# A change to a kernel

A Trainium2 kernel in raw Bass. Each change is traced through the code before it is run; then its result is given, and at the end why.

## The inputs

From the reference program:

~~~python
kernel_name = 'mk_xattn_seq_d1_seqx_r2_f32fa6'
~~~

The reference program's inputs, by name, type and shape:

~~~text
x: float32 [2, 2048, 640]
ctx_768: float32 [2, 128, 384]
L0_xattn_Wq: float32 [640, 640]
L0_xattn_Wk: float32 [384, 640]
L0_xattn_Wv: float32 [384, 640]
L0_xattn_Wq_ca: float32 [4, 640]
L0_xattn_Wk_ca: float32 [384, 640]
L0_xattn_Wv_ca: float32 [384, 640]
L0_xattn_Wout: float32 [640, 640]
L0_xattn_b_out: float32 [640]
~~~

## The kernel

This version passes the check below. Parts that the changes do not touch are left out, as marked.

~~~python
import numpy as np
import concourse.bass as bass
from concourse import mybir
from contextlib import ExitStack
F32, F32R = mybir.dt.float32, mybir.dt.float32r
ALU, ACT, AX = mybir.AluOpType, mybir.ActivationFunctionType, mybir.AxisListType
P = 128
B, S, H = 2, 2048, 640
NH, D = 8, 80
CAD = 384
NT = 4
NK = P - NT
SCALE = float(D) ** -0.5
TILES = S // P
KT = H // P
CT = CAD // P
SETS, R = 2, 4
BANK = 512
SLOTS = 32
HALF = H // 2
GROUPS = TILES // 2
G2 = 2 * P
YW = (NT - 1) * NH
YC = 2 * YW + 1
# ... lines 25 to 27 left out
QUADS = SETS * TILES
EW = R * CAD
E_BUFS, HI_BUFS, LO_BUFS = 3, 3, 2
X_BUFS = 3
UNITS = 2 * CT
# ... lines 33 to 39 stand in the diff
def head_pieces():
    return [[(h, max(h * D, j * P) - j * P, min((h + 1) * D, (j + 1) * P) - j * P) for h in range(NH)
             if h * D < (j + 1) * P and (h + 1) * D > j * P] for j in range(KT)]
def head_strips(pieces):
    before = [max([h * D - j * P for j in range(KT) for p in pieces[j] if p[0] == h] + [0]) for h in range(NH)]
    after = [max(P - D - (h * D - j * P) for j in range(KT) for p in pieces[j] if p[0] == h) for h in range(NH)]
    at = [before[0]]
# ... lines 47 to 65 left out
def s_at(j, h):
    k = 1 + h // 3 if h < 6 else 0
    at = mm_at(j, k)[0] + (YW * len(y_left(k - 1, j)) if k else 0)
    return at + (h % 3 if k else h - 6) * NK
def part_order():
    last = [(TILES - 2, 0), (TILES - 2, 1), (TILES - 1, 0), (TILES - 2, 2), (TILES - 1, 1), (TILES - 1, 2)]
# ... lines 72 to 80 stand in the diff
    with ctx:
        def sb(name, shape, dt=F32):
            return ctx.enter_context(nc.sbuf_tensor(name, shape, dt))
        def sem(name):
            return ctx.enter_context(nc.semaphore(name))
        ident = sb("ident", [P, P])
# ... lines 87 to 93 stand in the diff
        with nc.sbuf_tensor("wo_in", [P, KT, H], F32) as wo_in:
            pass
        wo_lo = sb("wo_lo", [P, KT, H], F32R)
# ... lines 97 to 103 stand in the diff
              nc.sbuf_tensor("ns0", [P, 2, CAD], F32) as ns0):
            pass
        mm_lo = sb("mm_lo", [P, MMW], F32R)
        xin = sb("xin", [P, X_BUFS, H])
        ctxT = sb("ctxT", [P, CT, B, P])
        with nc.sbuf_tensor("kT", [P, NH, B * P], F32) as kT:
            pass
        ex = sb("ex", [P, 2, NH, P])
# ... lines 112 to 125 left out
        rinv = sb("rinv", [P, 2, NH])
        rl = sb("rl", [P, CT, NH])
        s2 = sb("s2", [P, CT * NH, NT])
        m2 = sb("m2", [P, CT * NH])
        l2 = sb("l2", [P, CT * NH])
        r2 = sb("r2", [P, CT * NH])
        with nc.sbuf_tensor("xTr", [P, H], F32) as xTr:
# ... lines 133 to 142 stand in the diff
        with (nc.sbuf_tensor("xT_used", [P, H], F32), nc.sbuf_tensor("tmp", [P, YW, NH, 2], F32) as tmp,
              nc.sbuf_tensor("tmp_rest", [P, H - 2 * NH * YW + H], F32), nc.sbuf_tensor("bias", [P, H], F32) as bias):
            pass
        xT_hi = sb("xT_hi", [P, 2, KT, P], F32R)
        xT_lo = sb("xT_lo", [P, 2, KT, P], F32R)
        with nc.sbuf_tensor("wqT", [P, NH, H], F32) as wqT:
            with nc.sbuf_tensor("raw1", [P, KT * SETS, R, P], F32) as raw1:
                pass
            with (nc.sbuf_tensor("wk_in", [P, 2, CT, H], F32) as wk_in,
                  nc.sbuf_tensor("wq_in", [P, KT, H], F32) as wq_in, nc.sbuf_tensor("wqca_in", [NT, H], F32) as wqca_in,
                  nc.sbuf_tensor("v_ca", [B * NT, H], F32) as v_ca):
# ... lines 154 to 160 stand in the diff
        aTs = sb("aTs", [P, SETS, R, CAD], F32R)
        PS = ctx.enter_context(nc.psum_tensor("PS", [P, 8, BANK], F32))
        def flat(first, banks=2):
            return PS[:, first:first + banks, :].rearrange("p b n -> p (b n)")
        PARTS = part_order()
        PART_AT = {part: n for n, part in enumerate(PARTS)}
# ... lines 167 to 170 left out
        def s_ps(T, h):
            k = 1 + h // 3 if h < 6 else 0
            at = (2 * YW + h % 3 * NK) if k else (h - 6) * NK
# ... lines 174 to 176 left out
        def y_ps(T, k):
            at = slot(T, k) * BANK
# ... lines 179 to 181 left out
        def y_to(i, k, lo):
            at = lo * (YW + 1)
# ... lines 184 to 194 left out
        def mm_two(half, j, h):
            at, step = s_at(j, h), s_at(j, h + 1) - s_at(j, h)
            return half[:, at:at + 2 * step].rearrange("p (r k) -> p r k", r=2)[:, :, 0:NK]
        def mm_heads(half, j, k):
            at = s_at(j, (6, 0, 3)[k])
# ... lines 200 to 203 left out
        def y_runs(j):
            runs = []
            for k in range(2):
                at, w = mm_at(j, k + 1)
                if y_left(k, j):
                    runs.append((at, y_left(k, j)))
                if y_right(k, j):
                    runs.append((at + w - YW * len(y_right(k, j)), y_right(k, j)))
            return runs
        YRUNS = [(j, at, hs) for j in range(KT) for at, hs in y_runs(j)]
        def strip(half, j, h):
# ... lines 215 to 223 stand in the diff
            return 2 * (1 - i) if i < OWN else 2 * (i % 2)
        def ns_of(s):
            return (ns0, ns1)[s]
        def x_use(b, phase, i):
            return (2 * b + phase) * TILES + i
        def x_slot(u):
            return xin[:, u % X_BUFS, :]
        def x_loads(u):
# ... lines 232 to 237 stand in the diff
                                                            sem("wout_loaded"))
        wq_in_s = [sem("wq_loaded0"), sem("wq_loaded1")]
        bias_in = sem("bias_loaded")
        wca_ps, wca_made, ctxT_ps, ctxT_made, caT_made = sem("wca_ps"), sem("wca_made"), sem("ctxT_ps"), sem("ctxT_made"), sem("caT_made")
        kT_ps, kT_made, wqT_ps, wqT_made = sem("kT_ps"), sem("kT_made"), sem("wqT_ps"), sem("wqT_made")
        raw_ps, raw1_made, mmh_made, mml_made, ca0_made = sem("raw_ps"), sem("raw1_made"), sem("mmh_made"), sem("mml_made"), sem("ca0_made")
        v_ps, v_made, vca_in = sem("v_ps"), sem("v_made"), sem("vca_in")
        vsh_made, vsl_made, woh_made, wo_made = sem("vsh_made"), sem("vsl_made"), sem("woh_made"), sem("wo_made")
# ... lines 246 to 250 left out
        rinv_made, norm_made = sem("rinv_made"), sem("norm_made")
        ex_out, ex_in = [sem("ex_out0"), sem("ex_out1")], [sem("ex_in0"), sem("ex_in1")]
        ones_made, aTm_zero, aTm_ps, aTm_made, ash_made, as_made = (sem("ones_made"), sem("aTm_zero"), sem("aTm_ps"), sem("aTm_made"),
                                                                    sem("ash_made"), sem("as_made"))
        mx_ps, mx_made, m14_made, mraw_made, asm_made = sem("mx_ps"), sem("mx_made"), sem("m14_made"), sem("mraw_made"), sem("asm_made")
        rowmask_zero, rowmask_made = sem("rowmask_zero"), sem("rowmask_made")
        aT_ps, aTa_made, aTd_made = sem("aT_ps"), sem("aTa_made"), sem("aTd_made")
        sT_ps, e_made, eha_made, ehd_made, elo_made, pv_done = (sem("sT_ps"), sem("e_made"), sem("eha_made"), sem("ehd_made"),
                                                                sem("elo_made"), sem("pv_done"))
        acc_done, ehalf_made = sem("acc_done"), sem("ehalf_made")
        nsa_made, nsd_made, nT_ps, rl_made, tmp_made, s2_made = (sem("nsa_made"), sem("nsd_made"), sem("nT_ps"), sem("rl_made"),
# ... lines 262 to 270 stand in the diff
        stored = [sem("stored0"), sem("stored1")]
        block = ctx.enter_context(nc.Block())
        x_rows = x.rearrange("b s n -> (b s) n")
        out_rows = out.rearrange("b s n -> (b s) n")
        @block.sync
        def _(sp):
            def load_x(u):
# ... lines 278 to 281 left out
                blocks = x_rows[row:row + P, :].rearrange("(i t) (j q k) -> q t j i k", i=4, j=KT, q=4)
# ... lines 283 to 307 left out
            for b in range(B):
# ... lines 309 to 317 left out
                sp.wait_ge(exp_made, 3 * (b + 1) * TILES)
                sp.dma_start(ex_kept[b, TILES - 1], ex[:, (TILES - 1) % 2].rearrange("p h k -> p (h k)")).then_inc(ex_out[(TILES - 1) % 2], 16)
                def load_ex(i):
                    sp.dma_start(ex[:, i % 2].rearrange("p h k -> p (h k)"), ex_kept[b, i]).then_inc(ex_in[i % 2], 16)
                for u in range(2):
                    sp.wait_ge(ex_out[u], (b + 1) * TILES // 2 * 16)
                for u in range(2):
# ... lines 325 to 356 stand in the diff
            nc.gpsimd.memset(ident[:, :], 0.0).then_inc(ident0, 1)
            nc.gpsimd.memset(headmask[:, :, :], 1.0).then_inc(ident0, 1)
            pool.wait_ge(ident0, 3)
            nc.gpsimd.affine_select(out=ident[:, :], in_=ident[:, :], compare_op=ALU.not_equal, fill=1.0, base=0,
                                    pattern=[[-1, P]], channel_multiplier=1).then_inc(ident_made, 1)
            nc.gpsimd.affine_select(out=headmask[:, :, :], in_=headmask[:, :, :], compare_op=ALU.is_ge, fill=0.0, base=0,
                                    pattern=[[P, KT], [-D, NH]], channel_multiplier=1).then_inc(ident0, 1)
            pool.wait_ge(ident0, 4)
            nc.gpsimd.affine_select(out=headmask[:, :, :], in_=headmask[:, :, :], compare_op=ALU.is_gt, fill=0.0, base=D,
# ... lines 366 to 381 stand in the diff
                view = one[:, 0:1]
                for a in range(axes):
                    view = view.unsqueeze(2)
                return view.broadcast_to(shape)
            def g_columns(b):
                nc.gpsimd.tensor_tensor(mm_g(mm_hi), wca[:, :, :, :].rearrange("p j h t -> p j (h t)"), ones([P, KT, NH * NT], 1),
                                        ALU.mult).then_inc(mmgh_made, 1)
# ... lines 389 to 416 left out
            def normalise(b, i):
                T = b * TILES + i
                pool.wait_ge(rinv_made, T + 1)
                nc.gpsimd.tensor_tensor(ex[:, i % 2, :, 0:NK], ex[:, i % 2, :, 0:NK],
                                        rinv[:, i % 2, :].unsqueeze(2).broadcast_to([P, NH, NK]), ALU.mult).then_inc(norm_made, 1)
# ... lines 422 to 433 left out
            pool.wait_ge(vca_in, B * 16)
            z_rows = ybuf[:, :, :, :].rearrange("p i (m t) d -> p i m t d", t=3)
            nc.gpsimd.memset(z_rows[:, :, :, 0, :].bitcast(F32), 0.0).then_inc(z_made, 1)
            nc.gpsimd.memset(aTs[:, 0].bitcast(F32), 0.0).then_inc(aTs_zero, 1)
            for b in range(B):
                normalise(b, 0)
                if b:
# ... lines 441 to 451 stand in the diff
                normalise(b, 2)
                if b == 0:
                    for j in range(KT):
                        pool.wait_ge(woh_made, j + 1)
                        nc.gpsimd.tensor_tensor(wo_lo[:, j, :], wo_in[:, j, :], wo_hi[:, j, :].bitcast(F32), ALU.subtract).then_inc(wo_made, 1)
# ... lines 457 to 484 stand in the diff
        @block.scalar
        def _(act):
            def first_keys(b):
                act.wait_ge(aTm_ps, b + 1)
                act.wait_ge(aTm_zero, b + 1)
                for r in range(R):
                    nc.scalar.activation(aTm[r * SLOTS:r * SLOTS + 16, r, :], PS[r * SLOTS:r * SLOTS + 16, 7 if b else 2, 0:CAD],
                                         ACT.Copy).then_inc(aTm_made, 1)
# ... lines 493 to 496 left out
            for m in range(4 * KT):
                j, h = m // 4, 2 * (m % 4)
                act.wait_ge(raw_ps, m + 1)
                ps = PS[:, m % 8, :].rearrange("p (r b k) -> p r b k", r=2, b=B)
                nc.scalar.activation(mm_two(mm_hi, j, h), ps[:, :, 0, 0:NK], ACT.Copy).then_inc(mmh_made, 1)
                nc.scalar.activation(raw1[:, m // 2, 2 * (m % 2):2 * (m % 2) + 2, :], ps[:, :, 1, :], ACT.Copy).then_inc(raw1_made, 1)
            for b in range(B):
# ... lines 504 to 561 left out
                def quad_exps(p):
# ... lines 563 to 569 left out
                    if p % 2:
                        if p >= HI_BUFS:
                            act.wait_ge(pv_done, N - HI_BUFS + 1)
                        nc.scalar.activation(e_hi[:, p % HI_BUFS, :], flat(sT_bank(p), 3), ACT.Exp, scale=SCALE).then_inc(eha_made, 1)
                def take(s):
                    act.wait_ge(acc_done, b * SETS + s + 1)
                    nc.scalar.activation(ns_of(s)[0:2 * YC, 0, :], PS[0:2 * YC, 6, 0:CAD], ACT.Copy).then_inc(nsa_made, 1)
# ... lines 577 to 596 stand in the diff
                def oT(g):
                    if g:
                        act.wait_ge(out_ps, b * TILES + 2 * g)
# ... lines 600 to 605 stand in the diff
                    nc.scalar.activation(e2[:, g0:g1, :], e2[:, g0:g1, :], ACT.Exp, scale=-1.0).then_inc(e2_made, 1)
                def next_high(n):
                    j, k = n // 3, n % 3
# ... lines 609 to 621 stand in the diff
                    if b + 1 < B:
                        if g == 1:
                            act.wait_ge(raw_in, 3 * KT * 16)
                        for n in range(max(0, 2 * g - 2), 3 * KT if g + 1 == GROUPS else 2 * g):
                            next_high(n)
        @block.vector
        def _(dve):
# ... lines 629 to 672 left out
            for b in range(B):
                def x_blocks(b, i):
                    u = x_use(b, 0, i)
                    if b + i:
                        dve.wait_ge(xTl_made, b * TILES + i)
                    dve.wait_ge(x_in[u % X_BUFS], x_loads(u))
                    nc.vector.transpose(xTr[:, :], x_slot(u)).then_inc(xTr_made, 1)
# ... lines 680 to 820 left out
                def heads_sum(c):
                    ps = PS[:, 5 + c, 0:NH * YC].rearrange("p (h d) -> p h d", h=NH)
                    dve.wait_ge(nT_ps, CT * b + c + 1)
                    nc.vector.reciprocal(rl[:, c, :], ps[:, :, YW]).then_inc(rl_made, 1)
                    dve.wait_ge(rl_made, CT * b + c + 1)
                    for half in range(2):
                        last = nc.vector.tensor_tensor(tmp[:, :, :, half].rearrange("p d h -> p h d"), ps[:, :, half * (YW + 1):half * (YW + 1) + YW],
                                                       rl[:, c, :].unsqueeze(2).broadcast_to([P, NH, YW]), ALU.mult)
                    last.then_inc(tmp_made, 1)
                    dve.wait_ge(tmp_made, CT * b + c + 1)
                    nc.vector.tensor_reduce(s2[:, c * NH:(c + 1) * NH, 1:NT],
                                            tmp[:, :, :, :].rearrange("p (q t) h a -> p q t (h a)", t=NT - 1), AX.X, ALU.add).then_inc(s2_made, 1)
                def soft2(n):
                    g0, g1 = ((0, NH), (NH, CT * NH))[n]
                    dve.wait_ge(s2_made, CT * b + (1, CT)[n])
                    nc.vector.tensor_reduce(m2[:, g0:g1], s2[:, g0:g1, :], AX.X, ALU.min).then_inc(m2_made, 1)
                    dve.wait_ge(m2_made, 2 * b + n + 1)
                    nc.vector.tensor_tensor(e2[:, g0:g1, :], s2[:, g0:g1, :], m2[:, g0:g1].unsqueeze(2).broadcast_to([P, g1 - g0, NT]), ALU.subtract)\
                        .then_inc(s2d_made, 1)
                def probs2(n):
                    g0, g1 = ((0, NH), (NH, CT * NH))[n]
                    dve.wait_ge(e2_made, 2 * b + n + 1)
                    nc.vector.tensor_reduce(l2[:, g0:g1], e2[:, g0:g1, :], AX.X, ALU.add).then_inc(l2_made, 1)
# ... lines 844 to 855 stand in the diff
                        dve.wait_ge(oTh_made, (b * GROUPS + g) * KT + j + 1)
                        nc.vector.tensor_tensor(oT_lo[:, j, :], PS[:, oT_bank(g, j), 0:G2], oT_hi[:, j, :].bitcast(F32), ALU.subtract)\
                            .then_inc(oTl_made, 1)
                def add_x(i):
                    T, u = b * TILES + i, i % 2
                    x = x_slot(x_use(b, 1, i))
                    dve.wait_ge(out_ps, T + 1)
                    dve.wait_ge(xbias, T + 1)
                    if T >= 2:
                        dve.wait_ge(stored[u], (b * GROUPS + i // 2) * 16)
                    nc.vector.tensor_tensor(res[:, u, :].rearrange("p (f n) -> p f n", f=2), PS[:, out_bank(i):out_bank(i) + 2, 0:HALF],
                                            x.rearrange("p (f n) -> p f n", f=2), ALU.add).then_inc(res_made, 1)
# ... lines 868 to 872 left out
                def next_xT():
                    dve.wait_ge(xTr_made, (b + 1) * TILES + 1)
                    dve.wait_ge(xTh_made, (b + 1) * TILES + 1)
                    nc.vector.tensor_tensor(xT_lo[:, 0].rearrange("p k n -> p (k n)"), xTr[:, :],
                                            xT_hi[:, 0].bitcast(F32).rearrange("p k n -> p (k n)"), ALU.subtract).then_inc(xTl_made, 1)
                pT(0)
                take(1)
                pT(1)
# ... lines 881 to 911 stand in the diff
            pe.wait_ge(ident_made, 1)
            pe.wait_ge(ctx_in_s, 16)
            for c in range(CT):
                for b in range(B):
                    last = nc.tensor.transpose(PS[:, 4 + c, b * P:(b + 1) * P], ctx_tok[:, b, c * P:(c + 1) * P], ident[:, :])
                last.then_inc(ctxT_ps, 1)
            def kT_part(h, w, t0, t1):
                ps = PS[0:D, 4 + h // 2, h % 2 * B * P:(h % 2 + 1) * B * P].rearrange("p (b n) -> p b n", b=B)
# ... lines 920 to 928 left out
            for c in range(CT):
                pe.wait_ge(wk_in_s[c], 16)
                for h in range(NH):
                    if c == 0 and h % 2 == 0 and h < 6:
                        pe.wait_ge(ctxT_made, h // 2 + 1)
                    ps = PS[0:D, 4 + h // 2, h % 2 * B * P:(h % 2 + 1) * B * P].rearrange("p (b n) -> p b n", b=B)
# ... lines 935 to 972 left out
            for b in range(B):
# ... lines 974 to 1065 left out
                def sT(p):
# ... lines 1067 to 1077 left out
                    for r in range(R):
# ... lines 1079 to 1085 left out
                        while at < (r + 1) * CAD:
# ... lines 1087 to 1089 left out
                            at = to
                    last.then_inc(sT_ps, 1)
                def pv(p):
# ... lines 1093 to 1121 left out
                    last.then_inc(pv_done, 1)
                def nT(c):
                    for n in range(2 * SETS):
# ... lines 1125 to 1151 stand in the diff
                for p in range(QUADS):
                    if p + 2 < QUADS:
                        sT(p + 2)
                    else:
                        pT(p + 2 - QUADS)
                    pv(p)
                def own_heads():
                    passes = ((vs_hi, pT_hi), (vs_lo, pT_hi), (vs_hi, pT_lo))
                    for n, (vv, pp) in enumerate(passes):
                        if n == 0:
                            pe.wait_ge(vsl_made, (b + 1) * NH)
# ... lines 1163 to 1173 stand in the diff
                                pe.wait_ge(nsa_made, SETS * (b + 1))
                                pe.wait_ge(nsd_made, SETS * (b + 1))
                                nT(0)
# ... lines 1177 to 1183 stand in the diff
                            skip_group_check=True).then_inc(oT_ps, 1)
                def heads_T(g):
                    pe.wait_ge(pTl_made, b * TILES + 2 * g + 2)
                    for j in range(KT):
# ... lines 1188 to 1200 stand in the diff
                        pe.wait_ge(res_made, T if g == 1 and u == 0 else T - 1)
                    else:
                        pe.wait_ge(oTl_made, (b * GROUPS) * KT + (1, KT)[u])
                    for j in range(KT):
                        pe.wait_ge(oTl_made, (b * GROUPS + g) * KT + j + 1)
                        for n, (l, rr) in enumerate(((oT_hi, wo_hi), (oT_hi, wo_lo), (oT_lo, wo_hi))):
                            for f in range(2):
                                last = mul(PS[:, out_bank(2 * g + u) + f, 0:HALF], l[:, j, u * P:(u + 1) * P], rr[:, j, f * HALF:(f + 1) * HALF],
# ... lines 1209 to 1234 stand in the diff
        'L0_xattn_Wout', 'L0_xattn_b_out']
def kernel(**inputs):
    import concourse.bacc as bacc
# ... lines 1238 to 1248 left out
~~~

## The check

Each version is built for the chip and then run in the instruction-level simulator with its race detector on. The run must end, and the outputs must be finite and agree with the reference within bounds. A version can fail by a data race, a semaphore race, a deadlock, NaN or inf, wrong values, a read of memory that it has not written, or a refusal by the build. The simulator fills memory that was never written with NaN and refuses most reads of bytes that still belong to an earlier tile.

## Change 1, to the kernel above

~~~diff
--- before.py
+++ after.py
@@ -33,7 +33,8 @@
 UNITS_B = TILES * UNITS
 V_BANK = (6, 2, 6)
 OWN = 2
-EARLY = 5
+CHUNKS = ((2, 4), (4, 8), (8, 12), (12, 16))
+KEEP = 11
 HERE = 3
 LEFT = ({0: (0, 1), 1: (1,)}, {1: (2, 3), 2: (3,)})
 RIGHT = ({2: (4,), 3: (4, 5)}, {3: (6,), 4: (6, 7)})
@@ -72,9 +73,8 @@
     return [(i, k) for i in range(TILES - 2) for k in range(3)] + last
 def build(nc, x, ctx_in, wq, wk, wv, wqca, wkca, wvca, wout, bout, out):
     pairs = gather_pairs()
-    assert pairs[:EARLY] == [(i, 0) for i in range(EARLY)]
-    early = [n for n, (i, c) in enumerate(pairs) if OWN <= i < EARLY]
-    late = [n for n, (i, c) in enumerate(pairs) if i >= EARLY]
+    assert pairs[:CHUNKS[0][1]] == [(i, 0) for i in range(CHUNKS[0][1])]
+    chunk_pairs = [[n for n, (i, c) in enumerate(pairs) if i0 <= i < i1] for i0, i1 in CHUNKS]
     pieces = head_pieces()
     strip_at, strip_w = head_strips(pieces)
     ctx = ExitStack()
@@ -87,7 +87,9 @@
         one = sb("one", [P, 1])
         headmask = sb("headmask", [P, KT, NH])
         wca = sb("wca", [P, KT, NH, NT])
-        sel = sb("sel", [P, len(pairs), P])
+        with nc.sbuf_tensor("sel_f", [P, len(pairs), P], F32) as sel_f:
+            pass
+        sel = sb("sel", [P, len(pairs), P], F32R)
         with nc.sbuf_tensor("wv_in", [P, 2, CT, H], F32) as wv_in:
             pass
         wo_hi = sb("wo_hi", [P, KT, H], F32R)
@@ -97,7 +99,7 @@
         v_tok = sb("v_tok", [P, B, H])
         vs_hi = sb("vs_hi", [P, strip_w], F32R)
         vs_lo = sb("vs_lo", [P, strip_w], F32R)
-        with nc.sbuf_tensor("e_hi", [P, HI_BUFS, EW], F32R) as e_hi, nc.sbuf_tensor("vcab", [NH * NT, H], F32) as vcab:
+        with nc.sbuf_tensor("e_hi", [P, HI_BUFS, EW], F32R) as e_hi, nc.sbuf_tensor("vcab", [3 * NH * NT, H], F32R) as vcab:
             pass
         mm_hi = sb("mm_hi", [P, MMW], F32R)
         with (nc.sbuf_tensor("e_lo", [P, LO_BUFS, EW], F32R) as e_lo, nc.sbuf_tensor("e2nd", [P, EW], F32) as e2nd,
@@ -133,10 +135,11 @@
             pass
         e2 = sb("e2", [P, CT * NH, NT])
         p2 = sb("p2", [P, CT, NH * NT])
-        p2x = sb("p2x", [P, TILES, NH * NT])
+        p2s = sb("p2s", [P, CT, 3, NH * NT], F32R)
+        p2c = sb("p2c", [NH * NT, BANK])
         with nc.sbuf_tensor("ctx_tok", [P, B, CAD], F32) as ctx_tok:
             pass
-        with (nc.sbuf_tensor("ns1", [P, 2, CAD], F32) as ns1, nc.sbuf_tensor("p2T", [NH * NT, G2], F32) as p2T,
+        with (nc.sbuf_tensor("ns1", [P, 2, CAD], F32) as ns1, nc.sbuf_tensor("p2T", [3 * NH * NT, G2], F32R) as p2T,
               nc.sbuf_tensor("e01", [P, 2, EW], F32) as e01):
             pass
         aTm = sb("aTm", [P, R, CAD], F32R)
@@ -154,7 +157,7 @@
                 pass
         with (nc.sbuf_tensor("pT_hi", [P, NH, G2], F32R) as pT_hi, nc.sbuf_tensor("pT_lo", [P, NH, G2], F32R) as pT_lo,
               nc.sbuf_tensor("oT_hi", [P, KT, G2], F32R) as oT_hi, nc.sbuf_tensor("oT_lo", [P, KT, G2], F32R) as oT_lo,
-              nc.sbuf_tensor("res", [P, 2, H], F32) as res):
+              nc.sbuf_tensor("res", [P, 2, H], F32) as res, nc.sbuf_tensor("exT", [P, NH, G2], F32) as exT):
             pass
         gT = sb("gT", [P, SETS, S], F32R)
         ybuf = sb("ybuf", [P, TILES, 3 * NH // 2, YC], F32R)
@@ -215,9 +218,9 @@
             at = strip_at[h] - (h * D - j * P)
             return half[:, at:at + P]
         def pT_ps_of(i):
-            return flat((0, 2)[i]) if i < OWN else flat(4)
-        def pT_rows(i):
-            return NK if i < OWN else P
+            return flat((0, 2)[i])
+        def last_ex():
+            return e01[:, 0, 0:NH * P]
         def oT_bank(g, j):
             return (4, 0, 1, 6, 7)[j] if g == 0 else 6 + j % 2
         def out_bank(i):
@@ -232,6 +235,7 @@
             return sum(16 if v // TILES % 2 else 64 for v in range(u % X_BUFS, u + 1, X_BUFS))
         raw_kept = nc.dram_tensor("raw_kept", (P, KT * NH, P), F32, kind="Internal").ap()
         ex_kept = nc.dram_tensor("ex_kept", (B, TILES, P, NH * P), F32, kind="Internal").ap()
+        p2_kept = nc.dram_tensor("p2_kept", (B, NH * NT, S), F32, kind="Internal").ap()
         ident0, ident_made, mask_made, sel_made, vs_zero = sem("ident0"), sem("ident_made"), sem("mask_made"), sem("sel_made"), sem("vs_zero")
         dve_zero, ex_zero, aTs_zero = sem("dve_zero"), sem("ex_zero"), sem("aTs_zero")
         wqca_in_s, ctx_in_s, wk_in_s, wkca_in_s, wv_in_s, wout_in_s = (sem("wqca_loaded"), sem("ctx_loaded"), [sem("wk_loaded0"), sem("wk_loaded1"), sem("wk_loaded2")], sem("wkca_loaded"), sem("wv_loaded"),
@@ -262,9 +266,11 @@
                                                                  sem("tmp_made"), sem("s2_made"))
         m2_made, s2d_made, e2_made, l2_made, r2_made, p2_made = (sem("m2_made"), sem("s2d_made"), sem("e2_made"), sem("l2_made"),
                                                                  sem("r2_made"), sem("p2_made"))
-        p2x_ps, p2x_made, px_made = sem("p2x_ps"), sem("p2x_made"), sem("px_made")
+        p2h_made, p2l_made, sel_r = sem("p2h_made"), sem("p2l_made"), sem("sel_r")
+        p2c_ps, p2c_made, p2c_out, image_in, exT_made = sem("p2c_ps"), sem("p2c_made"), sem("p2c_out"), sem("image_in"), sem("exT_made")
+        last_in, last_out = sem("last_in"), sem("last_out")
         raw_out, raw_in, ca1_made, z_made = sem("raw_out"), sem("raw_in"), sem("ca1_made"), sem("z_made")
-        vcab_zero, vcab_in, p2T_made = sem("vcab_zero"), sem("vcab_in"), sem("p2T_made")
+        vcab_zero, vcab_loaded, p2T_made = sem("vcab_zero"), sem("vcab_loaded"), sem("p2T_made")
         pT_ps, pTh_made, pTl_made = sem("pT_ps"), sem("pTh_made"), sem("pTl_made")
         oT_ps, oTh_made, oTl_made = sem("oT_ps"), sem("oTh_made"), sem("oTl_made")
         out_ps, xbias, res_made = sem("out_ps"), sem("xbias"), sem("res_made")
@@ -325,32 +331,63 @@
                     load_ex(u)
                 sp.wait_ge(vca_in, B * 16)
                 sp.wait_ge(vcab_zero, b + 1)
-                for h in range(NH):
-                    sp.dma_start(vcab[h * NT:(h + 1) * NT, h * D:(h + 1) * D], v_tok[NK:P, b, h * D:(h + 1) * D]).then_inc(vcab_in, 16)
-                sp.wait_ge(pT_ps, b * TILES + 1)
-                load_ex(2)
-                sp.wait_ge(pv_done, (b + 1) * QUADS)
-                sp.dma_start(bias[:, :], bout.partition_broadcast(P)).then_inc(bias_in, 16)
-                sp.wait_ge(pT_ps, b * TILES + 2)
-                load_ex(3)
-                for i in range(TILES):
-                    T = b * TILES + i
-                    if i + 4 < TILES:
-                        sp.wait_ge(pT_ps, T + 3)
-                        load_ex(i + 4)
+                sp.wait_ge(vsl_made, (b + 1) * NH)
+                for m, half in enumerate((vs_hi, vs_hi, vs_lo)):
+                    for h in range(NH):
+                        sp.dma_start(vcab[(m * NH + h) * NT:(m * NH + h + 1) * NT, h * D:(h + 1) * D].bitcast(F32),
+                                     half[NK:P, strip_at[h]:strip_at[h] + D].bitcast(F32)).then_inc(vcab_loaded, 16)
+                def load_blocks(i):
+                    for q in range(4):
+                        sp.dma_start(ex[q * 32:(q + 1) * 32, i % 2].rearrange("t h (i k) -> t h i k", i=4),
+                                     ex_kept[b, i].rearrange("(i t) (h q k) -> q t h i k", i=4, h=NH, q=4)[q]).then_inc(ex_in[i % 2], 16)
+                def image_rows(g):
+                    n = next(n for n, (i0, i1) in enumerate(CHUNKS) if i0 <= 2 * g < i1)
+                    sp.wait_ge(p2c_out, (b * len(CHUNKS) + n + 1) * 16)
+                    sp.wait_ge(exT_made, b * (TILES - OWN) + 2 * g)
+                    sp.dma_start(exT[NK:P, :, :], p2_kept[b, :, g * G2:(g + 1) * G2].rearrange("(h t) n -> t h n", t=NT)).then_inc(image_in, 16)
+                def keep_image(n):
+                    i0, i1 = CHUNKS[n]
+                    sp.wait_ge(p2c_made, b * len(CHUNKS) + n + 1)
+                    sp.dma_start(p2_kept[b, :, i0 * P:i1 * P], p2c[:, 0:(i1 - i0) * P]).then_inc(p2c_out, 16)
+                def store(i):
+                    T = b * TILES + i
                     sp.wait_ge(res_made, T + 1)
                     sp.dma_start(out_rows[T * P:(T + 1) * P, :], res[:, i % 2, :]).then_inc(stored[i % 2], 16)
                     if i + X_BUFS < TILES or b + 1 < B:
                         load_x(x_use(b, 1, i) + X_BUFS)
-                    if i == 0 and b + 1 < B:
+                for i in range(OWN):
+                    sp.wait_ge(pT_ps, OWN * b + i + 1)
+                    load_blocks(OWN + i)
+                sp.wait_ge(elo_made, (b + 1) * QUADS)
+                sp.dma_start(last_ex(), ex_kept[b, TILES - 1]).then_inc(last_in, 16)
+                sp.dma_start(bias[:, :], bout.partition_broadcast(P)).then_inc(bias_in, 16)
+                keep_image(0)
+                sp.wait_ge(norm_made, (b + 1) * TILES)
+                sp.dma_start(ex_kept[b, TILES - 1], last_ex()).then_inc(last_out, 16)
+                image_rows(1)
+                for g in range(GROUPS):
+                    if g + 2 < GROUPS:
+                        if 2 * g + 6 == TILES:
+                            sp.wait_ge(last_out, (b + 1) * 16)
+                        load_blocks(2 * g + 4)
+                        load_blocks(2 * g + 5)
+                    store(2 * g)
+                    if g == 0 and b + 1 < B:
                         sp.wait_ge(raw_out, KT * 16)
                         sp.wait_ge(nT_ps, CT * (b + 1))
                         for j in range(KT):
                             for k, (h0, h1) in enumerate(((6, 8), (0, 3), (3, 6))):
                                 sp.dma_start(mm_heads(mm_lo, j, k).bitcast(F32), raw_kept[:, j * NH + h0:j * NH + h1, 0:NK]).then_inc(raw_in, 16)
+                    store(2 * g + 1)
+                    if g + 1 < GROUPS - 1:
+                        if g < len(CHUNKS) - 1:
+                            keep_image(g + 1)
+                        image_rows(g + 2)
             for u in range(2):
                 sp.wait_ge(stored[u], B * TILES // 2 * 16)
                 sp.wait_ge(ex_out[u], B * TILES // 2 * 16)
+            sp.wait_ge(last_out, B * 16)
+            sp.wait_ge(p2c_out, B * len(CHUNKS) * 16)
         @block.gpsimd
         def _(pool):
             nc.gpsimd.memset(one[:, :], 1.0).then_inc(ident0, 1)
@@ -366,16 +403,16 @@
                                     pattern=[[-P, KT], [D, NH]], channel_multiplier=-1).then_inc(mask_made, 1)
             for half in (vs_hi, vs_lo):
                 nc.gpsimd.memset(half[:, :].bitcast(F32), 0.0).then_inc(vs_zero, 1)
-            nc.gpsimd.memset(sel[:, :, :], 1.0).then_inc(sel_made, 1)
+            nc.gpsimd.memset(sel_f[:, :, :], 1.0).then_inc(sel_made, 1)
             pool.wait_ge(sel_made, 1)
             for n, (i, c) in enumerate(pairs):
                 base = (CAD - 1) * P * i - (S - 1) * P * c
-                nc.gpsimd.affine_select(out=sel[:, n, :], in_=sel[:, n, :], compare_op=ALU.is_ge, fill=0.0, base=base,
+                nc.gpsimd.affine_select(out=sel_f[:, n, :], in_=sel_f[:, n, :], compare_op=ALU.is_ge, fill=0.0, base=base,
                                         pattern=[[CAD - 1, P]], channel_multiplier=-(S - 1)).then_inc(sel_made, 1)
             pool.wait_ge(sel_made, 1 + len(pairs))
             for n, (i, c) in enumerate(pairs):
                 base = (CAD - 1) * P * i - (S - 1) * P * c
-                nc.gpsimd.affine_select(out=sel[:, n, :], in_=sel[:, n, :], compare_op=ALU.is_gt, fill=0.0,
+                nc.gpsimd.affine_select(out=sel_f[:, n, :], in_=sel_f[:, n, :], compare_op=ALU.is_gt, fill=0.0,
                                         base=(S - 1) - base, pattern=[[-(CAD - 1), P]],
                                         channel_multiplier=S - 1).then_inc(sel_made, 1)
             def ones(shape, axes):
@@ -441,11 +478,13 @@
                     pool.wait_ge(oT_ps, b * GROUPS * KT)
                     for u in range(2):
                         pool.wait_ge(stored[u], b * GROUPS * 16)
-                    nc.gpsimd.memset(z_rows[:, 0:TILES // 2, :, 0, :].bitcast(F32), 0.0).then_inc(z_made, 1)
+                    nc.gpsimd.memset(z_rows[:, 0:KEEP, :, 0, :].bitcast(F32), 0.0).then_inc(z_made, 1)
                 pool.wait_ge(vs_zero, 2)
                 value_strips(b)
                 normalise(b, 1)
                 if b == 0:
+                    pool.wait_ge(sel_made, 1 + 2 * len(pairs))
+                    nc.gpsimd.tensor_tensor(sel[:, :, :], sel_f[:, :, :], ones([P, len(pairs), P], 1), ALU.mult).then_inc(sel_r, 1)
                     pool.wait_ge(wout_in_s, 16)
                     for j in range(KT):
                         nc.gpsimd.tensor_tensor(wo_hi[:, j, :], wo_in[:, j, :], ones([P, H], 0), ALU.mult).then_inc(woh_made, 1)
@@ -457,28 +496,19 @@
                 for i in range(3, TILES - 1):
                     normalise(b, i)
                 pool.wait_ge(sc_ps, 3 * (b + 1) * TILES)
-                nc.gpsimd.memset(vcab[:, :], 0.0).then_inc(vcab_zero, 1)
-                def gathered(i):
-                    T = b * TILES + i
-                    pool.wait_ge(ex_in[i % 2], (b * GROUPS + i // 2 + 1) * 16)
-                    if i + 1 == TILES:
-                        normalise(b, i)
-                        pool.wait_ge(norm_made, (b + 1) * TILES)
-                    pool.wait_ge(p2x_made, 2 * b + (1 if i < EARLY else 2))
-                    nc.gpsimd.tensor_tensor(ex[:, i % 2, :, NK:P], p2x[:, i, :].rearrange("p (h t) -> p h t", h=NH), ones([P, NH, NT], 1),
-                                            ALU.mult).then_inc(px_made, 1)
+                nc.gpsimd.memset(vcab[:, :].bitcast(F32), 0.0).then_inc(vcab_zero, 1)
                 def add_bias(i):
                     u = x_use(b, 1, i)
                     pool.wait_ge(x_in[u % X_BUFS], x_loads(u))
                     nc.gpsimd.tensor_tensor(x_slot(u), x_slot(u), bias[:, :], ALU.add).then_inc(xbias, 1)
-                for i in range(OWN, 4):
-                    gathered(i)
+                pool.wait_ge(last_in, (b + 1) * 16)
+                pool.wait_ge(rinv_made, (b + 1) * TILES)
+                nc.gpsimd.tensor_tensor(last_ex().rearrange("p (h k) -> p h k", h=NH)[:, :, 0:NK], last_ex().rearrange("p (h k) -> p h k", h=NH)[:, :, 0:NK],
+                                        rinv[:, (TILES - 1) % 2, :].unsqueeze(2).broadcast_to([P, NH, NK]), ALU.mult).then_inc(norm_made, 1)
                 pool.wait_ge(bias_in, (b + 1) * 16)
                 pool.wait_ge(oT_ps, (b * GROUPS + 1) * KT)
                 for i in range(TILES):
                     add_bias(i)
-                    if i + 4 < TILES:
-                        gathered(i + 4)
                     if b == 0 and i == 3:
                         g_columns(1)
                         y_columns(1)
@@ -577,20 +607,24 @@
                 for p in range(QUADS):
                     quad_exps(p)
                 def pT(i):
-                    T, n = b * TILES + i, pT_rows(i)
-                    act.wait_ge(pT_ps, T + 1)
-                    if i >= 2:
+                    T = b * TILES + i
+                    if i < OWN:
+                        act.wait_ge(pT_ps, OWN * b + i + 1)
+                        nc.scalar.activation(pT_hi[0:NK, :, i % 2 * P:(i % 2 + 1) * P], pT_ps_of(i)[0:NK].rearrange("p (h n) -> p h n", h=NH),
+                                             ACT.Copy).then_inc(pTh_made, 1)
+                    else:
+                        act.wait_ge(image_in, (b * (GROUPS - 1) + i // 2) * 16)
                         act.wait_ge(oT_ps, (b * GROUPS + i // 2) * KT)
-                    nc.scalar.activation(pT_hi[0:n, :, i % 2 * P:(i % 2 + 1) * P], pT_ps_of(i)[0:n].rearrange("p (h n) -> p h n", h=NH),
-                                         ACT.Copy).then_inc(pTh_made, 1)
+                        nc.scalar.activation(pT_hi[:, :, i % 2 * P:(i % 2 + 1) * P], exT[:, :, i % 2 * P:(i % 2 + 1) * P], ACT.Copy).then_inc(pTh_made, 1)
                 def take_p2T():
-                    act.wait_ge(p2x_ps, 2 * b + 1)
-                    nc.scalar.activation(p2T[:, :], PS[0:NH * NT, 5, 0:G2], ACT.Copy).then_inc(p2T_made, 1)
-                def take_p2x(n):
-                    i0, i1, bank, at = ((OWN, EARLY, 5, G2), (EARLY, TILES, 7, 0))[n]
-                    act.wait_ge(p2x_ps, 2 * b + n + 1)
-                    nc.scalar.activation(p2x[:, i0:i1].rearrange("p i n -> p (i n)"), PS[:, bank, at:at + (i1 - i0) * 32], ACT.Copy)\
-                        .then_inc(p2x_made, 1)
+                    act.wait_ge(p2c_ps, b * len(CHUNKS) + 1)
+                    nc.scalar.activation(p2T[:, :], PS[0:3 * NH * NT, 5, 0:G2], ACT.Copy).then_inc(p2T_made, 1)
+                def take_p2c(n):
+                    (i0, i1), (bank, at) = CHUNKS[n], ((5, G2), (4, 0), (5, 0), (4, 0))[n]
+                    act.wait_ge(p2c_ps, b * len(CHUNKS) + n + 1)
+                    if b or n:
+                        act.wait_ge(p2c_out, (b * len(CHUNKS) + n) * 16)
+                    nc.scalar.activation(p2c[:, 0:(i1 - i0) * P], PS[0:NH * NT, bank, at:at + (i1 - i0) * P], ACT.Copy).then_inc(p2c_made, 1)
                 pT(0)
                 pT(1)
                 take(1)
@@ -600,6 +634,8 @@
                     for j in range(KT):
                         act.wait_ge(oT_ps, (b * GROUPS + g) * KT + j + 1)
                         nc.scalar.activation(oT_hi[:, j, :], PS[:, oT_bank(g, j), 0:G2], ACT.Copy).then_inc(oTh_made, 1)
+                        if g == 1 and j == 2:
+                            take_p2c(1)
                 def soft2(n):
                     act.wait_ge(s2d_made, 2 * b + n + 1)
                     g0, g1 = ((0, NH), (NH, CT * NH))[n]
@@ -609,13 +645,15 @@
                     nc.scalar.activation(mm_heads(mm_hi, j, k), mm_heads(mm_lo, j, k).bitcast(F32), ACT.Copy).then_inc(mmh_made, 1)
                 soft2(0)
                 take_p2T()
-                take_p2x(0)
+                take_p2c(0)
                 for g in range(GROUPS):
                     oT(g)
+                    if g == 1:
+                        take_p2c(2)
+                    if g == 2:
+                        take_p2c(3)
                     if g + 1 < GROUPS:
                         pT(2 * g + 2)
-                        if g == 1:
-                            take_p2x(1)
                         pT(2 * g + 3)
                     if g == 0:
                         soft2(1)
@@ -844,12 +882,24 @@
                     dve.wait_ge(l2_made, 2 * b + n + 1)
                     nc.vector.reciprocal(r2[:, g0:g1], l2[:, g0:g1]).then_inc(r2_made, 1)
                     dve.wait_ge(r2_made, 2 * b + n + 1)
-                    nc.vector.tensor_tensor(p2[:, :, :].rearrange("p c (h t) -> p (c h) t", t=NT)[:, g0:g1, :], e2[:, g0:g1, :],
-                                            r2[:, g0:g1].unsqueeze(2).broadcast_to([P, g1 - g0, NT]), ALU.mult).then_inc(p2_made, 1)
+                    c0, c1 = g0 // NH, g1 // NH
+                    rep = r2[:, g0:g1].unsqueeze(2).broadcast_to([P, g1 - g0, NT])
+                    nc.vector.tensor_tensor(p2[:, c0:c1, :].rearrange("p c (h t) -> p (c h) t", t=NT), e2[:, g0:g1, :], rep, ALU.mult)\
+                        .then_inc(p2_made, 1)
+                    dve.wait_ge(p2_made, 2 * b + n + 1)
+                    for m in (0, 2):
+                        nc.vector.tensor_copy(p2s[:, c0:c1, m, :], p2[:, c0:c1, :]).then_inc(p2h_made, 1)
+                    dve.wait_ge(p2h_made, 2 * (2 * b + n + 1))
+                    nc.vector.tensor_tensor(p2s[:, c0:c1, 1, :], p2[:, c0:c1, :], p2s[:, c0:c1, 0, :].bitcast(F32), ALU.subtract).then_inc(p2l_made, 1)
+                def blocks_T(i):
+                    loads = b * (TILES // 2 - 1) * 64 + (b + 1) * 16 + i // 2 * 64
+                    dve.wait_ge(ex_in[i % 2], loads)
+                    nc.vector.transpose(exT[:, :, i % 2 * P:(i % 2 + 1) * P], ex[:, i % 2]).then_inc(exT_made, 1)
                 def pT(i):
-                    T, n = b * TILES + i, pT_rows(i)
+                    T = b * TILES + i
                     dve.wait_ge(pTh_made, T + 1)
-                    nc.vector.tensor_tensor(pT_lo[0:n, :, i % 2 * P:(i % 2 + 1) * P], pT_ps_of(i)[0:n].rearrange("p (h n) -> p h n", h=NH),
+                    n, ps = (NK, pT_ps_of(i)[0:NK].rearrange("p (h n) -> p h n", h=NH)) if i < OWN else (P, exT[:, :, i % 2 * P:(i % 2 + 1) * P])
+                    nc.vector.tensor_tensor(pT_lo[0:n, :, i % 2 * P:(i % 2 + 1) * P], ps,
                                             pT_hi[0:n, :, i % 2 * P:(i % 2 + 1) * P].bitcast(F32), ALU.subtract).then_inc(pTl_made, 1)
                 def oT(g):
                     for j in range(KT):
@@ -881,31 +931,37 @@
                 heads_sum(0)
                 soft2(0)
                 probs2(0)
+                blocks_T(2)
+                blocks_T(3)
                 for g_ in range(GROUPS):
                     oT(g_)
                     if g_ + 1 < GROUPS:
                         pT(2 * g_ + 2)
-                    elif b + 1 < B:
-                        dve.wait_ge(px_made, (b + 1) * (TILES - OWN))
-                        x_blocks(b + 1, 0)
+                        pT(2 * g_ + 3)
+                    if g_ == 0:
+                        heads_sum(1)
+                        heads_sum(2)
+                        soft2(1)
                     add_x(2 * g_)
                     if g_ == 0:
-                        heads_sum(1)
-                    if g_ + 1 < GROUPS:
-                        pT(2 * g_ + 3)
-                    if g_ == 0:
-                        heads_sum(2)
-                        soft2(1)
+                        probs2(1)
+                        add_x(1)
                     if b + 1 < B:
                         for n in range(max(0, 2 * g_ - 2), 3 * KT if g_ + 1 == GROUPS else 2 * g_):
                             next_low(n)
                         if g_ + 4 == GROUPS:
+                            dve.wait_ge(last_out, (b + 1) * 16)
                             first_keys(b + 1)
                         if g_ + 1 == GROUPS:
+                            dve.wait_ge(p2c_out, (b + 1) * len(CHUNKS) * 16)
+                            x_blocks(b + 1, 0)
                             next_xT()
-                    add_x(2 * g_ + 1)
-                    if g_ == 0:
-                        probs2(1)
+                    if g_ + 2 < GROUPS:
+                        dve.wait_ge(pTl_made, b * TILES + 2 * g_ + 4)
+                        blocks_T(2 * g_ + 4)
+                        blocks_T(2 * g_ + 5)
+                    if g_:
+                        add_x(2 * g_ + 1)
         @block.tensor
         def _(pe):
             mul = nc.tensor.matmul
@@ -1125,27 +1181,26 @@
                         last = nc.tensor.transpose(PS[:, 5 + c, n * 2 * YC:(n + 1) * 2 * YC], ns_of(n // 2)[0:2 * YC, n % 2, c * P:(c + 1) * P],
                                                    ident[0:2 * YC, 0:2 * YC])
                     last.then_inc(nT_ps, 1)
-                def gather(ns, n):
-                    i0, bank, first = ((OWN, 5, G2), (EARLY, 7, 0))[n]
-                    for m in ns:
-                        i, c = pairs[m]
-                        at = first + (i - i0) * 32
-                        last = mul(PS[:, bank, at:at + 32], sel[:, m, :], p2[:, c, :], skip_group_check=True,
-                                   start=(m == 0 or pairs[m - 1][0] != i), stop=(m + 1 == len(pairs) or pairs[m + 1][0] != i))
-                    last.then_inc(p2x_ps, 1)
+                def gather(n):
+                    (i0, i1), (bank, first) = CHUNKS[n], ((5, G2), (4, 0), (5, 0), (4, 0))[n]
+                    if n >= 2:
+                        pe.wait_ge(p2c_made, b * len(CHUNKS) + n - 1)
+                    blocks = sorted({pairs[m][1] for m in chunk_pairs[n]})
+                    for c in blocks:
+                        ms = [m for m in chunk_pairs[n] if pairs[m][1] == c]
+                        at, w = first + (pairs[ms[0]][0] - i0) * P, len(ms) * P
+                        for lo in range(2):
+                            last = mul(PS[0:NH * NT, bank, at:at + w], p2s[:, c, lo, :], sel[:, ms[0]:ms[-1] + 1, :].rearrange("p m n -> p (m n)"),
+                                       skip_group_check=True, start=(n > 0 and c == blocks[0] and lo == 0), stop=(c == blocks[-1] and lo == 1))
+                    last.then_inc(p2c_ps, 1)
                 def pT(i):
-                    T, n = b * TILES + i, pT_rows(i)
-                    if i < OWN:
-                        pe.wait_ge(ex_in[i], (b * GROUPS + 1) * 16)
-                        if i == 0:
-                            pe.wait_ge(e_made, (b + 1) * QUADS - 1)
-                        else:
-                            pe.wait_ge(eha_made, (b + 1) * QUADS // 2)
+                    pe.wait_ge(ex_in[i], (b * (TILES // 2 - 1) * 4 + b + 1) * 16)
+                    if i == 0:
+                        pe.wait_ge(e_made, (b + 1) * QUADS - 1)
                     else:
-                        pe.wait_ge(px_made, b * (TILES - OWN) + i - OWN + 1)
-                        pe.wait_ge(pTl_made, T)
+                        pe.wait_ge(eha_made, (b + 1) * QUADS // 2)
                     for h in range(NH):
-                        last = nc.tensor.transpose(pT_ps_of(i)[0:n, h * P:(h + 1) * P], ex[:, i % 2, h, 0:n], ident[:, :])
+                        last = nc.tensor.transpose(pT_ps_of(i)[0:NK, h * P:(h + 1) * P], ex[:, i % 2, h, 0:NK], ident[:, :])
                     last.then_inc(pT_ps, 1)
                 sT(0)
                 sT(1)
@@ -1163,11 +1218,11 @@
                             pe.wait_ge(pTh_made, b * TILES + 2)
                             pe.wait_ge(pTl_made, b * TILES + 1)
                         if n == 2:
-                            pe.wait_ge(sel_made, 1 + 2 * len(pairs))
-                            pe.wait_ge(p2_made, 2 * b + 1)
-                            mul(PS[0:NH * NT, 5, 0:G2], p2[:, 0, :], sel[:, 0:OWN, :].rearrange("p i n -> p (i n)"), start=True, stop=True,
-                                skip_group_check=True)
-                            gather(early, 0)
+                            pe.wait_ge(sel_r, 1)
+                            pe.wait_ge(p2l_made, 2 * b + 1)
+                            mul(PS[0:3 * NH * NT, 5, 0:G2], p2s[:, 0].rearrange("p m n -> p (m n)"), sel[:, 0:OWN, :].rearrange("p i n -> p (i n)"),
+                                start=True, stop=True, skip_group_check=True)
+                            gather(0)
                             pe.wait_ge(pTl_made, b * TILES + 2)
                         for j in range(KT):
                             if n == 0 and j == 3:
@@ -1177,7 +1232,7 @@
                             for k, (h, c0, c1) in enumerate(pieces[j]):
                                 mul(PS[:, oT_bank(0, j), 0:G2], strip(vv, j, h)[0:NK], pp[0:NK, h, :], start=(n == 0 and k == 0), stop=False,
                                     skip_group_check=True)
-                    pe.wait_ge(vcab_in, (b + 1) * NH * 16)
+                    pe.wait_ge(vcab_loaded, (b + 1) * 3 * NH * 16)
                     pe.wait_ge(p2T_made, b + 1)
                     for j in range(KT):
                         mul(PS[:, oT_bank(0, j), 0:G2], vcab[:, j * P:(j + 1) * P], p2T[:, :], start=False, stop=True,
@@ -1188,13 +1243,14 @@
                         pe.wait_ge(oTl_made, (b * GROUPS + g) * KT + j - 1)
                         if g == 1 and j < 2:
                             pe.wait_ge(tmp_made, CT * b + 2 + j)
-                        if g == 2 and j == 1:
-                            pe.wait_ge(p2x_made, 2 * b + 2)
                         for n, (vv, pp) in enumerate(((vs_hi, pT_hi), (vs_lo, pT_hi), (vs_hi, pT_lo))):
                             for k, (h, c0, c1) in enumerate(pieces[j]):
                                 last = mul(PS[:, 6 + j % 2, 0:G2], strip(vv, j, h), pp[:, h, :],
                                            start=(n == 0 and k == 0), stop=(n == 2 and k + 1 == len(pieces[j])))
                         last.then_inc(oT_ps, 1)
+                        if g == 1 and j == 2:
+                            pe.wait_ge(p2l_made, 2 * b + 2)
+                            gather(1)
                 def output(g, u):
                     T = b * TILES + 2 * g + u
                     if g:
@@ -1209,26 +1265,17 @@
                                            start=(j == 0 and n == 0), stop=(j == KT - 1 and n == 2))
                     last.then_inc(out_ps, 1)
                 own_heads()
-                pe.wait_ge(oTl_made, b * GROUPS * KT + 1)
-                pT(2)
                 pe.wait_ge(wo_made, KT)
                 output(0, 0)
                 nT(1)
                 nT(2)
-                pT(3)
                 output(0, 1)
                 for g in range(1, GROUPS):
                     heads_T(g)
-                    if g + 1 < GROUPS:
-                        pT(2 * g + 2)
-                    if g == 1:
-                        pe.wait_ge(p2_made, 2 * b + 2)
-                        pe.wait_ge(oTl_made, (b * GROUPS + g) * KT + 4)
-                        gather(late, 1)
+                    if g < 3:
+                        gather(g + 1)
                     output(g, 0)
-                    if g + 1 < GROUPS:
-                        pT(2 * g + 3)
-                    elif b + 1 < B:
+                    if g + 1 == GROUPS and b + 1 < B:
                         first_keys(b + 1)
                     output(g, 1)
 _INS = ['x', 'ctx_768', 'L0_xattn_Wq', 'L0_xattn_Wk', 'L0_xattn_Wv', 'L0_xattn_Wq_ca', 'L0_xattn_Wk_ca', 'L0_xattn_Wv_ca',
~~~

### Trace

1. Hunks in order:
 - Constants: `CHUNKS`, `KEEP` replace `EARLY`; `chunk_pairs` replaces early/late.
 - SBUF: `sel_f`/`sel` F32R at one address; `vcab` 96 rows F32R; `p2s`, `p2c` replace `p2x`; `p2T` 96 rows; `exT` added after `res`.
 - Helpers: `last_ex()` = first 4096 B of `e01`; `pT_ps_of` only for tiles 0 and 1. DRAM `p2_kept`. New semaphores.
 - SP: 24 `vcab` DMAs, `load_blocks`, `image_rows`, `keep_image`, a new output loop.
 - Pool: `sel` rounding, `KEEP` memset, last-tile normalise through `last_ex()`, `gathered` gone.
 - ACT: `pT` from `exT`, `take_p2c` from banks 5 and 4.
 - DVE: `p2s` split, `blocks_T`, reordered loop.
 - PE: `gather` into banks 5, 4, 5, 4; `pT` only for tiles 0 and 1.

2. Layout under `exT`. `pT_hi` and `pT_lo` take 8192 B each, `oT_hi`, `oT_lo` and `res` 5120 B each, so `exT` is 31744 to 39936. After `pass`, `gT` takes 0 to 16384 and `ybuf` starts there with 12·49·4 = 2352 B per tile. `exT` therefore covers `ybuf` bytes 15360 to 23552, tiles 6 to 10. `KEEP = 11` zeroes tiles 0 to 10 again, after `oT_ps, b * GROUPS * KT`, which follows the last `pT_hi`/`pT_lo` and so the last read of `exT`. The first write, `blocks_T(2)`, follows `heads_sum(0)`, behind `nT_ps` and `nsa_made`/`nsd_made`.

3. `last_ex()`. From the start of `ns1`: `ns1` 3072, `p2T` 1024, `e01` 4096 to 16384. `aTm` ends at 6144, then `xT_used` 6144 to 8704, `tmp` to 10240, `tmp_rest` to 13824, `bias` to 16384. The 4096 B end at 8192, inside `aTm` and `xT_used`. Does `tmp` collide? No, it starts at 8704. SP waits for every `elo_made` before both new DMAs. DVE waits `last_out` before `first_keys(b + 1)` and, later, `x_blocks`, so `aTm` and `xT_hi` slot 0 are not rewritten early.

4. `xTr` is 2560 B. Over it lie `e2` 384, `p2` 384, `p2s` 1152 and `p2c` from 1920. The removed `px_made` wait guarded this. Its successor `p2c_out, (b + 1) * len(CHUNKS) * 16` means all four images left, so every gather has read `p2s`. Net growth is 1152 B; the total cannot be formed from the printed lines.

5. `ex_in` counts. `load_ex` adds 16. Tiles 2, 4..14 and 3, 5..15 give seven loads of 64 per slot. PE waits `(b*28+b+1)*16`: 16, then 480 = 448+32. `blocks_T(2)` in batch 0 waits 16+64 = 80; tile 14 waits 16+448 = 464; batch 1, tile 2 waits 448+32+64 = 544. All agree. Can a later load fill an earlier wait? `load_blocks(4)` follows `image_rows(1)`, which waits `exT_made` 2; `load_blocks(6)` follows `exT_made` 4. The slot has been read each time.

6. Transpose layout. Partition q·32+t, column (h, i, k) receives source row i·32+t, column (h, q, k). Transposing each 32×32 block gives `exT[q*32+k, h, i*32+t]`, a full transpose. Rows 124 to 127 hold spare columns until `image_rows` overwrites them, after `exT_made`. ACT waits `image_in`: tile 2 needs 16, tile 14 needs 112, batch 1 tile 2 needs 128. `blocks_T(2g+4)` waits `pTl_made` 2g+4, so both readers of the old contents are done.

7. The last tile. `ex_kept[b,15]` is read after `ex_out` was met, normalised in `last_ex()`, then written back. `load_blocks(15)` runs at g = 5, where `2 * g + 6 == TILES` waits `last_out`. `norm_made` still reaches 16 per batch.

8. Gather arithmetic. Block edges fall near positions 684 and 1368, inside tiles 5 and 10; `gather_pairs` itself is left out. In row order there are 18 pairs. Chunk (4,8): block 0 covers tiles 4, 5; block 1 tiles 5, 6, 7 at column offset 128, width 384. Does tile 5 add while 6 and 7 overwrite? The first matmul starts the bank; the Trainium skill's PSUM page says a matmul without the first flag adds where the bit is set and overwrites where clear. That gives the right sums. Chunk 0 has no start, but the preceding 96-row matmul with `start=True` cleared bank 5 over quadrants 0 to 2, and wrote only columns 0:256. Its columns 256:512 are thus overwritten, then receive the low part.

9. Bank reuse. Gather 1 in bank 4 comes after `heads_T(1)` at j = 2, whose wait is (b·8+1)·5+1, past all first-group reads. Gather 2 waits `p2c_made` 1; ACT did `take_p2T` before that copy, and PE already waited `p2T_made`. Gather 3 waits count 2. Output banks are 0 to 3 and `heads_T` uses 6 and 7. The next batch's reuse of banks 4 and 5 is covered, since heads for tiles 12 onward need image chunk 3.

10. Split values. `p2s` holds hi, lo, hi; `vcab` loads `vs_hi, vs_hi, vs_lo`. The products are the three wanted terms. `vcab_loaded` reaches 24·16 per batch. The source and destination are both viewed as F32, so these SP DMAs do not cast. `sel` is rounded in place after `1 + 2 * len(pairs)`, and PE waits `sel_r`.

11. Deadlock, first trip: `pT(2)` on ACT needs image 1, from chunk 0, taken before the loop; SP's `norm_made` needs only pool, whose `last_in` SP issued earlier. DVE runs `oT(0)`, `pT(2)`, `pT(3)`, then `heads_sum(1)`; PE reaches `nT(1)` after `output(0,0)`, which needs `oTl_made` and `wo_made` only. Then `probs2(1)` frees gather 1, and `add_x(1)` frees `output(1,0)`.

12. Trip g = 1: SP stores 0 and 1, keeps image 1 once ACT passes oT(1) at j = 2, then sends rows for g = 2. DVE reached `oT(1)` after `blocks_T(4)`, `blocks_T(5)`, already loaded. `take_p2c(2)` waits `p2c_out` 2. At g = 2 `keep_image(3)` waits a copy needing `p2c_out` 3, issued at the end of g = 1. On the last trip, x use 32 is loaded after store 13, before `x_blocks(1, 0)`. No cycle shows.

13. Do stale counts survive? `pT_ps` now rises by 2 per batch; both printed waits use `OWN * b`. Next-batch writes to `ex` on ACT come after `pT(15)`, whose `image_in` implies all transposes. Left-out waits cannot be read.

14. No fault found. The riskiest new access is the shared `exT`: the DVE transpose, a DMA into its last rows, and two readers, closed by `exT_made`, `image_in` and `pTl_made`. Residual doubt is SBUF space and builder treatment of `vcab` written through F32 views. The forecast is a pass.

Verdict before the run: it passes the check (chance of passing: 77 in 100).

### Result

The version passed the check.

## Why change 1 passed

A near version read memory that it had not written, or went out of bounds:

~~~text
RuntimeError: Attempt to read data for sbuf tensor ybuf (id: 79) accessed memory that's potentially conflicting with
  - exT (line 160, 
~~~

From that version to this one:

~~~diff
--- before.py
+++ after.py
@@ -35,5 +35,5 @@
 OWN = 2
 CHUNKS = ((2, 4), (4, 8), (8, 12), (12, 16))
-KEEP = 10
+KEEP = 11
 HERE = 3
 LEFT = ({0: (0, 1), 1: (1,)}, {1: (2, 3), 2: (3,)})
~~~

The place most easily broken is the tail of `exT`, the new last tensor in the block that begins where `gT` and then `ybuf` begin. Before it lie 2·8192 + 2·5120 + 5120 = 31744 B, so `exT` ends at 39936. `gT` takes 16384, which puts the end of `exT` at 23552 B into `ybuf`. A tile of `ybuf` is 12·49·4 = 2352 B, and ten are 23520. So `exT` reaches 32 B into tile 10, the first eight floats of that tile's first `t = 0` row.

In the printed code those rows get their zeros only from the Pool memsets, all tiles at the start and `z_rows[:, 0:KEEP, :, 0, :]` when `b` is nonzero. With `KEEP = 10` the second memset stops at tile 9, and a `ybuf` read meets bytes that belong to `exT`; the message names that pair. The read is likely batch 1's. The only differing line is `KEEP = 11`, which covers tile 10. The wait `oT_ps, b * GROUPS * KT` puts the memset after the last use of `exT`.

The rule comes from the code's sizes and the stated check that refuses bytes of another tile. The kernel before could stop at `TILES // 2`: `res` ended 15360 B into `ybuf`, inside tile 6.

On a chip. No chip run of this version is shown, and a pass in the simulator leaves that open.

The trace in hindsight. The forecast was right. Step 2 decided it: it placed `exT` over `ybuf` bytes 15360 to 23552, found tiles 6 to 10, and closed this with `KEEP = 11`; the recount agrees, with only 32 B of tile 10 covered. Step 14 ranks `exT` as the riskiest access but credits `exT_made`, `image_in` and `pTl_made`, leaving out the memset that the near version shows to be needed.

Step 12 is false in "Trip g = 1: SP stores 0 and 1": the SP loop stores tiles `2 * g` and `2 * g + 1`, so these belong to g = 0, as do `keep_image(1)` and `image_rows(2)`. By the same count store 13, after which x use 32 is loaded, belongs to g = 6 and not to the last trip, though `x_blocks(1, 0)` still comes later. The absence of a cycle still holds.

The pass settles the doubts about SBUF space and the F32 views of `vcab` for build and simulator. Step 13 left unseen waits open.

To carry over. When a tensor is appended to a scratch block that shares addresses with a buffer zeroed once and only partly zeroed again, divide its new end by the buffer's tile size and check that the second memset covers the last tile touched, even by a few bytes.
